# A change to a kernel

A Trainium2 kernel in raw Bass. Each change is traced through the code before it is run; then its result is given, and at the end why.

## The reference

~~~python
import numpy as np
import jax
import jax.numpy as jnp
def _softmax(x, axis=-1):
    return jax.nn.softmax(x, axis=axis)
def _gelu(x):
    return jax.nn.gelu(x, approximate=True)
def _silu(x):
    return jax.nn.silu(x)
def _sigmoid(x):
    return jax.nn.sigmoid(x)
def _layernorm(x, axis=-1, eps=1e-5):
    m = jnp.mean(x, axis=axis, keepdims=True)
    v = jnp.var(x, axis=axis, keepdims=True)
    return (x - m) / jnp.sqrt(v + eps)
def _scatter_add(tgt, idx, src, axis=0):
    return tgt.at[idx].add(src)
def _segment_sum(src, seg, n):
    return jax.ops.segment_sum(src, seg, n)
kernel_name = 'mk_adj_resnorm_d1_adj_256_fcae62'
def setup_inputs(seed: int = 0):
    np.random.seed(seed)
    _w = jnp.asarray
    def _rec_inputs():
        import jax
        import jax.numpy as jnp
        _gk = jax.random.key(seed)
        x = -0.0002928 + 1 * jax.random.normal(jax.random.fold_in(_gk, 1), (8, 2048, 256), jnp.float32)
        _a = jax.random.bernoulli(jax.random.fold_in(_gk, 2), 0.015625, (8, 2048, 2048))
        _a = jnp.logical_or(_a, jnp.swapaxes(_a, -1, -2))
        _a = jnp.logical_or(_a, jnp.eye(2048, dtype=bool))
        adj = _a.astype(jnp.int32)
        return x, adj
    x, adj = _rec_inputs()
    def _L0_gnn_setup():
        import jax, jax.numpy as jnp
        import numpy as np
        ALPHA = 0.2
        NEG_INF = -9000000000000000.0
        key = jax.random.key(seed)
        k1, k2, k3, k4 = jax.random.split(key, 4)
        B, N, D = (8, 2048, 256)
        h = jax.random.normal(k1, (B, N, D), dtype=jnp.float32)
        adj = jax.random.randint(k2, (B, N, N), 0, 2, dtype=jnp.int32)
        W = jax.random.normal(k3, (D, D), dtype=jnp.float32) * (1.0 / np.sqrt(D))
        a = jax.random.normal(k4, (2 * D, 1), dtype=jnp.float32) * 0.05
        return {'h': h, 'adj': adj, 'W': W, 'a': a}
    _L0_gnn_all = _L0_gnn_setup()
    _L0_gnn_in = {k: v for k, v in _L0_gnn_all.items() if k in ('W', 'a', )}
    del _L0_gnn_all
    return {
        "x": x,
        "adj": adj,
        "L0_gnn_W": _L0_gnn_in["W"],
        "L0_gnn_a": _L0_gnn_in["a"],
    }
def reference(x, adj, L0_gnn_W, L0_gnn_a):
    import jax
    import jax.numpy as jnp
    def _L0_gnn_ref(h, adj, W, a):
        import jax, jax.numpy as jnp
        import numpy as np
        ALPHA = 0.2
        NEG_INF = -9000000000000000.0
        Wh = jnp.einsum('bnd,od->bno', h, W)
        D = Wh.shape[-1]
        a1, a2 = (a[:D, 0], a[D:, 0])
        s1 = Wh @ a1
        s2 = Wh @ a2
        e = jax.nn.leaky_relu(s1[:, :, None] + s2[:, None, :], negative_slope=ALPHA)
        e = jnp.where(adj > 0, e, NEG_INF)
        attention = jax.nn.softmax(e, axis=-1)
        h_prime = jnp.einsum('bij,bjd->bid', attention, Wh)
        return h_prime
    x = _layernorm(x + _L0_gnn_ref(x, adj, L0_gnn_W, L0_gnn_a), axis=-1)
    return x
_drawn_inputs = setup_inputs
def setup_inputs(seed=0):
    import zlib
    import numpy as np
    out = dict(_drawn_inputs(seed))
    spreads = {}
    factors = {}
    for name, (base, spread) in spreads.items():
        noise = np.random.default_rng([zlib.crc32(name.encode()), seed]).standard_normal(out[name].shape)
        drawn = base * np.exp(spread * noise) if base else spread * noise
        out[name] = jnp.asarray(drawn.astype(out[name].dtype))
    for name, factor in factors.items():
        out[name] = (out[name] * factor).astype(out[name].dtype)
    return out
~~~

## The kernel

This version passes the check below. Parts that the changes do not touch are left out, as marked.

~~~python
import math
from contextlib import ExitStack
import concourse.bass as bass
from concourse import mybir
P = 128
ALPHA = 0.2
NEG_INF = -9.0e15
LN_EPS = 1e-5
SCORE_BOUND = 6.0
VAR_MIN, VAR_MAX = 1e-3, 256.0
XW_SCALE = 64.0
WH_SCALE = XW_SCALE * XW_SCALE
D_SCALE = 16.0
LOG_D = math.log(D_SCALE / WH_SCALE)
Q_SCALE = 64.0
LOG_Q = math.log(Q_SCALE)
Q_MIN = Q_SCALE * math.exp(-(1 - ALPHA) * SCORE_BOUND)
Q_MAX = Q_SCALE * math.exp((1 - ALPHA) * SCORE_BOUND)
ROUND_DOWN = 1 - 2.0 ** -11
ALU = mybir.AluOpType
ACT = mybir.ActivationFunctionType
F32 = mybir.dt.float32
# ... lines 23 to 27 left out
AX_X = mybir.AxisListType.X
QE, CE, DE = range(3)
NX = 3
S2, S1 = range(2)
class Count:
    def __init__(self):
        self.base, self.n = 0, 0
    def round(self, base):
        self.base, self.n = base, 0
    def add(self, k=1):
        self.n += k
        return self.base + self.n
def gat_kernel(nc, x, adj, W, a, out):
    B, N, D = x.shape
    KB = D // P
    NT = N // P
    R = 4
    GR = R * P
    GN = N // GR
    TQ = 4
    QC = TQ * P
    NM = NX + D
    D1 = D - 1
    PM = NX + D1
    NG = NM + 2
    STEPS = B * NT
    GROUPS = B * GN
    XS = 3
# ... lines 56 to 58 left out
    outf = out.rearrange("b n d -> (b n) d")
    s1_dram = nc.dram_tensor("s1_rows", [GROUPS, GR], F32, kind="Internal").ap()
    with ExitStack() as ctx:
        def sb(name, shape, dt=F32):
            return ctx.enter_context(nc.sbuf_tensor(name, shape, dt))
        def psum(name, shape, dt=F32):
            return ctx.enter_context(nc.psum_tensor(name, shape, dt))
        def sem(name):
            return ctx.enter_context(nc.semaphore(name))
# ... lines 68 to 79 left out
        xT = sb("xT", [P, 2, 2, KB, P], F16)
        yb = sb("yb", [P, 2, R, D])
        dj = sb("dj", [P, 2])
        qc = sb("qc", [P, STEPS, 2])
        words = sb("words", [P, STEPS, 2])
        down = sb("down", [P, 4, 2])
        rd = sb("rd", [P, 2])
        sums = sb("sums", [P, 2, R])
        nmu = sb("nmu", [P, 2, R])
        ssq = sb("ssq", [P, 2, R])
        ve = sb("ve", [P, 2, R])
        rs = sb("rs", [P, 2])
        nb = sb("nb", [P, 2])
        sq = sb("sq", [P, D])
        upper = sb("upper", [P, D])
        z = sb("z", [P, D])
        tot = sb("tot", [P, 2])
        code = sb("code", [P, 2, 2 * P], I32)
        bits = sb("bits", [P, 4], I32)
        consts = sb("consts", [P, 6])
        ok = sb("ok", [P, 2, R])
        all_ok = sb("all_ok", [P, 4])
        in_range = sb("in_range", [P, 2, STEPS, 2])
        verdict = sb("verdict", [P, 1], I32)
        ones = sb("ones", [P, P])
        zeros = sb("zeros", [P, R, 1])
        g_st = sb("g_st", [P, 16])
        spare = sb("spare", [P, 5])
        ps_c = psum("ps_c", [P, 512])
        ps_e = psum("ps_e", [P, 512])
        acc = [psum(f"acc{i}", [P, 512]) for i in range(2)]
        ps_x = [psum(f"ps_x{i}", [P, 512]) for i in range(2)]
        ps_w = [psum(f"ps_w{i}", [P, 512]) for i in range(2)]
        w_in = sem("w_in")
        ident_zero = sem("ident_zero")
        ident_ok = sem("ident_ok")
        wt_ps = sem("wt_ps")
        wt_ok = sem("wt_ok")
# ... lines 118 to 124 left out
        s1_in = [sem(f"s1_in{i}") for i in range(2)]
        stored = [sem(f"stored{i}") for i in range(2)]
        mask_ok = sem("mask_ok")
        folded = sem("folded")
# ... lines 129 to 138 left out
        ext_ok = sem("ext_ok")
        dj_ok = sem("dj_ok")
        hi_ok = sem("hi_ok")
        lo_ok = sem("lo_ok")
        acc_ps = sem("acc_ps")
        words_ok = sem("words_ok")
        y_ok = sem("y_ok")
        up_ok = sem("up_ok")
        z_ok = sem("z_ok")
        last_ok = sem("last_ok")
        wp_ok = sem("wp_ok")
        mean_ok = sem("mean_ok")
        sq_ok = sem("sq_ok")
        rs_ok = sem("rs_ok")
        o_ok = sem("o_ok")
        ok_all = sem("ok_all")
        ok_all_chain = sem("ok_all_chain")
        ok_ps = sem("ok_ps")
        verdict_ok = sem("verdict_ok")
        g_x_in = sem("g_x_in")
        g_xT_ps = sem("g_xT_ps")
        g_xT_ok = sem("g_xT_ok")
        g_wh_ps = sem("g_wh_ps")
        g_wh_ok = sem("g_wh_ok")
        g_s2_out = sem("g_s2_out")
        g_s2_in = sem("g_s2_in")
        g_adj_in = sem("g_adj_in")
        g_xr_in = sem("g_xr_in")
        g_mask_ok = sem("g_mask_ok")
        g_e_ok = sem("g_e_ok")
        g_p_ok = sem("g_p_ok")
        g_pT_ps = sem("g_pT_ps")
# ... lines 171 to 178 left out
        dve_chain = sem("dve_chain")
        pool_chain = sem("pool_chain")
        hi_chain = sem("hi_chain")
        U0, A0 = 2, 1
        wp = yb[:, 1].rearrange("p r d -> p (r d)")[:, 0:KB * PM].rearrange("p (k o) -> p k o", k=KB)
        g_x = xg[:, 0, 0]
        g_xT = s1r[:, 0, 0:KB * P].rearrange("p (k n) -> p k n", k=KB)
# ... lines 186 to 194 left out
        LOW, HIGH = 0, 1
# ... lines 196 to 200 left out
        HI, LO = 0, 1
# ... lines 202 to 214 left out
        def row_home(r):
            return r // R % 2, r % R, r % 2
        def x_home(X):
            if X == XS:
                return xr[:, 1], x_first, 16
            slot, turn = (X, 1) if X < XS else ((X - 1) % XS, (X - 1) // XS + 1)
            return xg[:, slot], x_in[slot], turn * 16
        def wait(eng, s, value):
            if not isinstance(value, int) or value > 0:
                eng.wait_ge(s, value)
        def run(group):
            for g in range(GROUPS):
                group(g // GN, g % GN // 2, g % 2, g // GN % 2)
        @block.sync
        def _(sp):
# ... lines 230 to 232 left out
            def known(*values):
                for value in values:
                    if not isinstance(value, int):
                        sp.compute_val(value)
            def x_rows(X):
                return xf[bass.ds(X * GR, GR), :].rearrange("(c p) d -> p c d", p=P)
            def load_quad(X, c, masks):
                src = adjf[bass.ds(X * GR, GR), c * QC:(c + 1) * QC].rearrange("(p r) j -> p r j", r=R)
                known(src.offset * 4, masks)
                wait(sp, mask_ok, masks)
                sp.dma_start(adj_q[:, c], src).then_inc(adj_in[c], 16)
            def load_x(X):
                home, signal, _ = x_home(X)
                if X > XS:
                    sp.wait_ge(xT_ps, (X - (3 if X > 6 else 4)) * 4 + 4)
                sp.dma_start(home, x_rows(X)).then_inc(signal, 16)
            for X in range(4):
# ... lines 250 to 255 left out
            def group(b, gp, gpar, par):
                G = b * GN + gp * 2 + gpar
                if G + 6 < GROUPS:
                    load_x(G + 6)
                if -1 <= G < GROUPS - 2:
                    src = s1_dram[bass.ds(G + 2, 1), :].broadcast_to([P, GR])
                    wait(sp, s1_out[gpar], 32 * b + 16 * gp + 32)
                    wait(sp, w_ok, G * 4 + 4)
                    sp.dma_start(s1r[:, gpar], src).then_inc(s1_in[gpar], 16)
                for c in range(4):
                    X, slot = (G + 2, 3) if c == 0 else (G + 3, c - 1)
                    if X < GROUPS:
                        load_quad(X, slot, G * 4 + c + 8)
                    if c == 1 and G < GROUPS - 1:
                        wait(sp, mean_ok, G * 4)
                        if G < 1:
                            sp.wait_ge(xT_ps, G * 4 + 16)
                        sp.dma_start(xr[:, (gpar + 1) % 2], x_rows(G + 1)).then_inc(xr_in[(gpar + 1) % 2], 16)
            group(-1, 1, 1, 1)
            run(group)
            def general():
                with sp.Fori(0, B) as b:
                    with sp.Fori(0, NT) as t:
                        k = b * NT + t
                        rows = xf[bass.ds(k * P, P), :]
                        known(k + 1, rows.offset * 4)
                        sp.wait_ge(g_xT_ps, k + 1)
                        sp.dma_start(g_x, rows).then_inc(g_x_in, 16)
                    row = g_s2_dram[bass.ds(b, 1), :]
                    known((b + 1) * NT + 1, row.offset * 4)
                    sp.wait_ge(g_wh_ok, (b + 1) * NT + 1)
                    with nc.allow_non_contiguous_dma("one word of a partition and tile"):
                        sp.dma_start(row.rearrange("o (t p) -> p (o t)", p=P), g_wh[:, :, NM + S2]).then_inc(g_s2_out, 16)
                    known((b + 1) * 16)
                    sp.wait_ge(g_s2_out, (b + 1) * 16)
                    sp.dma_start(g_s2, row.broadcast_to([P, N])).then_inc(g_s2_in, 16)
                    with sp.Fori(0, NT) as t:
                        k = b * NT + t
                        rows, arows, orows = xf[bass.ds(k * P, P), :], adjf[bass.ds(k * P, P), :], outf[bass.ds(k * P, P), :]
                        known(k + 1, rows.offset * 4, arows.offset * 4, orows.offset * 4)
                        sp.wait_ge(g_mask_ok, k + 1)
                        sp.dma_start(g_adj, arows).then_inc(g_adj_in, 16)
                        sp.wait_ge(g_res_ok, k + 1)
                        sp.dma_start(g_xr, rows).then_inc(g_xr_in, 16)
                        sp.wait_ge(g_y_ok, k + 1)
                        sp.dma_start(orows, g_out).then_inc(g_stored, 16)
                sp.wait_ge(g_stored, B * NT * 16 + 16)
            sp.wait_ge(verdict_ok, 1)
            with sp.If(sp.value_load(verdict[0:1, 0:1], min_val=0, max_val=1) != 0):
                general()
        @block.gpsimd
        def _(pool):
            nc.gpsimd.memset(ident[:], 0.0).then_inc(ident_zero, 1)
            pool.wait_ge(ident_zero, 1)
            nc.gpsimd.affine_select(out=ident[:], in_=ident[:], compare_op=ALU.not_equal, fill=1.0, base=0,
                                    pattern=[[-1, P]], channel_multiplier=1).then_inc(ident_ok, 1)
            pool.wait_ge(consts_ok, 14)
            K = 3
            def four_words(X):
                wait(pool, ext_ok, X * 4 + 4)
                four = qc[:, bass.ds(X * 4, 4), :]
                nc.gpsimd.tensor_tensor(word_half[:, bass.ds(X * 4, 4), :, HIGH], four,
                                        down[:], ALU.mult).then_inc(hi_chain, 1)
                wait(pool, hi_chain, X + 1)
                nc.gpsimd.tensor_tensor(word_half[:, bass.ds(X * 4, 4), :, LOW], four,
                                        word_half[:, bass.ds(X * 4, 4), :, HIGH],
                                        ALU.subtract).then_inc(words_ok, 1)
            def group(b, gp, gpar, par):
                for c in range(4):
                    at = At(b, gp, gpar, c, par)
                    if c == 2 and at.proj:
                        four_words(at.G + 4)
                    slot, row, i = row_home(at.s)
                    s = at.s
                    if c == 0:
                        wait(pool, xr_in[slot], 32 * b + 16 * gp + 16)
                        wait(pool, stored[slot], 32 * b + 16 * gp + 16)
                        nc.gpsimd.tensor_tensor(yb[:, slot, :, D1:D], xr[:, slot, :, D1:D], zeros[:], ALU.add).then_inc(last_ok, 1)
                    wait(pool, y_ok, s + 1 + U0)
                    nc.gpsimd.tensor_tensor(tot[:, i:i + 1], sums[:, slot, row:row + 1], xr[:, slot, row, D1:D],
                                            ALU.add).then_inc(pool_chain, 1)
                    wait(pool, last_ok, at.G + 1)
                    wait(pool, pool_chain, s * K + 1)
                    nc.gpsimd.tensor_tensor(nmu[:, slot, row:row + 1], tot[:, i:i + 1], consts[:, 2:3],
                                            ALU.mult).then_inc(mean_ok, 1)
                    wait(pool, sq_ok, s + 1)
                    nc.gpsimd.tensor_scalar(ve[:, slot, row:row + 1], ssq[:, slot, row:row + 1], 1.0 / D, LN_EPS,
                                            ALU.mult, ALU.add).then_inc(pool_chain, 1)
                    wait(pool, o_ok, s - 1)
                    wait(pool, pool_chain, s * K + 2)
                    nc.gpsimd.tensor_tensor(rs[:, i:i + 1], ve[:, slot, row:row + 1], consts[:, 1:2], ALU.pow).then_inc(pool_chain, 1)
                    wait(pool, mean_ok, s + 1)
                    wait(pool, pool_chain, s * K + 3)
                    nc.gpsimd.tensor_tensor(nb[:, i:i + 1], nmu[:, slot, row:row + 1], rs[:, i:i + 1],
                                            ALU.mult).then_inc(rs_ok, 1)
            for X in range(GN):
                four_words(X)
            run(group)
        @block.tensor
        def _(pe):
            pe.wait_ge(ident_ok, 1)
            pe.wait_ge(w_in, 32)
            for kb in range(KB):
                for ob in range(KB):
                    mm = pe.transpose(acc[0][:, kb * D + ob * P:kb * D + (ob + 1) * P],
                                      w_sb[:, ob, kb * P:(kb + 1) * P], ident[:])
            mm.then_inc(acc_ps, A0)
            for kb in range(KB):
# ... lines 364 to 367 left out
            PARTS = ((0, 0), (1, 0), (0, 1))
            def x_tile(n):
                home, signal, value = x_home(n // R)
                if n % R == 0:
                    pe.wait_ge(signal, value)
                for kb in range(KB):
                    mm = pe.transpose(ps_x[n % 2][:, kb * P:(kb + 1) * P], home[:, n % R, kb * P:(kb + 1) * P], ident[:])
                mm.then_inc(xT_ps, 1)
            def project(i):
                for kb in range(KB):
                    for xp, wp in PARTS:
                        mm = pe.matmul(ps_w[i][:, 0:PM], xT[:, i, xp, kb, :], wt_hl[:, wp, kb, :],
                                       start=(kb == 0 and xp + wp == 0), stop=(kb == KB - 1 and wp == 1))
                mm.then_inc(wh_ps, 1)
# ... lines 382 to 395 left out
            def first_batch():
                x_tile(0)
                x_tile(1)
                pe.wait_ge(wt_lo_ok, 1)
                for n in range(NT):
                    pe.wait_ge(xT_ok, n + 1)
                    if n + 2 <= NT:
                        x_tile(n + 2)
                    wait(pe, lo_ok, n - 1)
                    project(n % 2)
                    if n == 5:
                        pe.wait_ge(words_ok, 1)
                        for i in range(TQ):
                            mm = pe.transpose(acc[0][:, i * P:(i + 1) * P], words[:, i, 0:1].broadcast_to([P, P]), ident[:])
                        mm.then_inc(row_ps, 1)
                        code_pair(0, 0, 0)
                    if n == 10:
                        code_pair(1, 1, 2)
            first_batch()
            def group(b, gp, gpar, par):
                for c in range(4):
                    at = At(b, gp, gpar, c, par)
                    s, G, n, m = at.s, at.G, at.s + 16, at.s + 4
                    if at.split and c % 2 == 0 and s > 0:
                        code_pair(G * 2 + 2 + c // 2, c // 2, m)
                    if at.xpose or at.proj:
                        pe.wait_ge(xT_ok, n + 1)
                    if at.xpose:
                        x_tile(n + 1)
                    if at.proj:
                        pe.wait_ge(lo_ok, n - 1)
                        project(c % 2)
                    wait(pe, z_ok, s - 1)
                    for q in range(4):
                        if s == 0 and q == 3:
                            code_pair(2, 0, 4)
                        if c == 0:
                            pe.wait_ge(w_ok, G * 4 + q + 1)
                            pe.wait_ge(lo_ok, b * NT + q * TQ + TQ)
                        mm = aggregate(c, gpar, par, range(q * TQ, q * TQ + TQ))
                    mm.then_inc(acc_ps, 1)
            run(group)
            pe.wait_ge(ok_all, 1)
            pe.matmul(ps_w[0][:, 0:1], ones[:], all_ok[:, 2:3], start=True, stop=True).then_inc(ok_ps, 1)
            def general():
                with pe.Fori(0, B) as b:
                    with pe.Fori(0, NT) as t:
                        k = b * NT + t
                        pe.wait_ge(g_x_in, (k + 1) * 16)
                        for kb in range(KB):
                            mm = pe.transpose(ps_x[0][:, kb * P:(kb + 1) * P], g_x[:, kb * P:(kb + 1) * P], ident[:])
                        mm.then_inc(g_xT_ps, 1)
                        pe.wait_ge(g_xT_ok, k + 1)
                        pe.wait_ge(g_wh_ok, k + 1)
                        for kb in range(KB):
                            mm = pe.matmul(ps_w[0][:, 0:NG], g_xT[:, kb, :], wt[:, kb, :],
                                           start=(kb == 0), stop=(kb == KB - 1))
                        mm.then_inc(g_wh_ps, 1)
                    with pe.Fori(0, NT) as t:
                        k = b * NT + t
                        pe.wait_ge(g_p_ok, k + 1)
                        for j in range(NT):
                            mm = pe.transpose(g_ps_t[j // TQ][:, j % TQ * P:(j % TQ + 1) * P],
                                              g_e[:, j * P:(j + 1) * P], ident[:])
                        mm.then_inc(g_pT_ps, 1)
                        pe.wait_ge(g_pT_ok, k + 1)
                        pe.wait_ge(g_res_ok, k + 1)
                        for j in range(NT):
                            mm = pe.matmul(ps_x[0][:, 0:D], g_pT[:, j, :], g_wh[:, j, NX:NM],
                                           start=(j == 0), stop=(j == NT - 1))
                        mm.then_inc(g_o_ps, 1)
# ... lines 467 to 470 left out
        def _(act):
            act.wait_ge(consts_ok, 14)
            nc.scalar.activation(spare[:, 0:1], consts[:, 0:1], ACT.Exp)
            act.wait_ge(wt_ps, 1)
            nc.scalar.activation(wt[:, :, NX:NM], acc[0][:, 0:KB * D].rearrange("p (k o) -> p k o", k=KB), ACT.Copy)
            sc12 = acc[1][:, 0:2 * KB].rearrange("p (k o) -> p k o", k=KB)
# ... lines 477 to 479 left out
            def x_high(n):
                act.wait_ge(xT_ps, n + 1)
                wait(act, wh_ps, n - 1)
                nc.scalar.activation(xT[:, n % 2, 0], ps_x[n % 2][:, 0:KB * P].rearrange("p (k o) -> p k o", k=KB),
                                     ACT.Copy, scale=XW_SCALE).then_inc(xT_hi_ok, 1)
            def values(n):
                i, bank = n % 2, ps_w[n % 2]
                act.wait_ge(wh_ps, n + 1)
                wait(act, lo_ok, n - 1)
                nc.scalar.activation(dj[:, i:i + 1], bank[:, DE:DE + 1], ACT.Exp,
                                     scale=1 / WH_SCALE, bias=consts[:, 3:4]).then_inc(dj_ok, 1)
                nc.scalar.activation(qc[:, n], bank[:, QE:CE + 1],
                                     ACT.Exp, scale=1 / WH_SCALE, bias=consts[:, 4:5]).then_inc(ext_ok, 1)
                act.wait_ge(dj_ok, n + 1)
                nc.scalar.activation(v[:, n // NT % 2, n % NT, HI], bank[:, NX:NX + D], ACT.Identity,
                                     scale=dj[:, i:i + 1]).then_inc(hi_ok, 1)
            def store_row(X):
                act.wait_ge(words_ok, X + 1)
                with nc.allow_non_contiguous_dma("512 words"):
                    act.dma_start(s1_dram[bass.ds(X, 1), :].rearrange("o (c p) -> p (o c)", p=P),
                                  words[:, bass.ds(X * 4, 4), 0]).then_inc(s1_out[X % 2], 16)
            def mask_quad(q):
                slot = q % TQ
                act.wait_ge(adj_in[slot], (q // TQ + 1) * 16)
                wait(act, code_ok, (q - TQ) // 2 + 1)
                act.wait_ge(mask_ok, q)
                nc.scalar.activation(
                    bytes_of[:, slot * QC * R:(slot + 1) * QC * R].rearrange("p (j r) -> p r j", r=R),
                    adj_q[:, slot], ACT.Sign, bias=consts[:, 5:6]).then_inc(mask_ok, 1)
            x_high(0)
            act.wait_ge(wt_ok, 1)
            act.wait_ge(wp_ok, 1)
            nc.scalar.activation(wt_hl[:, 0], wp, ACT.Copy, scale=XW_SCALE).then_inc(wt_hi_ok, 1)
            x_high(1)
            def upper_half(r):
                act.wait_ge(acc_ps, r + 1 + A0)
                wait(act, z_ok, r)
                nc.scalar.activation(upper[:], acc[r % 2][:, D:2 * D], ACT.Copy).then_inc(up_ok, 1)
            def squares(r):
                slot, row, i = row_home(r)
                act.wait_ge(mean_ok, r + 1)
                wait(act, sq_ok, r)
                nc.scalar.activation(sq[:], yb[:, slot, row], ACT.Square, bias=nmu[:, slot, row:row + 1],
                                     accum_out=ssq[:, slot, row:row + 1]).then_inc(sq_ok, 1)
            def normalise(r):
                slot, row, i = row_home(r)
                act.wait_ge(rs_ok, r + 1)
                nc.scalar.activation(yb[:, slot, row], yb[:, slot, row], ACT.Identity,
                                     bias=nb[:, i:i + 1], scale=rs[:, i:i + 1]).then_inc(o_ok, 1)
                if row == 3:
                    act.wait_ge(o_ok, r + 1)
                    act.dma_start(outf[bass.ds(r // R * GR, GR), :].rearrange("(c p) d -> p c d", p=P),
                                  yb[:, slot]).then_inc(stored[slot], 16)
            def first_batch():
                for n in range(NT):
                    if n + 2 <= NT:
                        x_high(n + 2)
                    values(n)
                    if n == 5:
                        act.wait_ge(row_ps, 1)
                        nc.scalar.activation(s1r[:, 0], acc[0][:], ACT.Copy).then_inc(s1_in[0], 16)
                    if n in (8, 12):
                        store_row(n // 4 - 1)
                    if n in (5, 8, 12, 14, 15):
                        mask_quad((5, 8, 12, 14, 15).index(n) + 2)
            first_batch()
            def group(b, gp, gpar, par):
                for c in range(4):
                    at = At(b, gp, gpar, c, par)
                    s, n = at.s, at.s + 16
                    if s > 0:
                        upper_half(s - 1)
                    if at.xpose:
                        x_high(n + 1)
                    if c == 1 and at.s1_out:
                        wait(act, s1_in[1 - gpar], 32 * b + 16 * gp + 16 * ((gpar + 1) // 2) + 16)
                        store_row(at.G + 3)
                    if at.proj:
                        values(n)
                    if at.mask:
                        mask_quad(s + 7)
                    if s > 1:
                        normalise(s - 2)
                    if s > 0:
                        squares(s - 1)
            run(group)
            upper_half(STEPS - 1)
            normalise(STEPS - 2)
            squares(STEPS - 1)
            normalise(STEPS - 1)
            for i in range(2):
                act.wait_ge(stored[i], GROUPS // 2 * 16 + 16)
            def general():
                with act.Fori(0, B * NT) as k:
                    act.wait_ge(g_e_ok, k + 1)
                    nc.scalar.activation(g_e, g_e, ACT.Exp, bias=g_st[:, 1:2],
                                         accum_out=g_st[:, 2:3]).then_inc(g_p_ok, 1)
                    act.wait_ge(g_var_ok, k + 1)
                    nc.scalar.activation(g_st[:, 12:13], g_st[:, 11:12], ACT.Sqrt).then_inc(g_std_ok, 1)
            act.wait_ge(verdict_ok, 1)
            with act.If(act.value_load(verdict[0:1, 0:1], min_val=0, max_val=1) != 0):
                general()
        @block.vector
        def _(dve):
            nc.vector.memset(consts[:, 0:1], LN_EPS).then_inc(consts_ok, 1)
            nc.vector.memset(consts[:, 1:2], -0.5).then_inc(consts_ok, 1)
            nc.vector.memset(consts[:, 2:3], -1.0 / D).then_inc(consts_ok, 1)
            nc.vector.memset(consts[:, 3:4], LOG_D).then_inc(consts_ok, 1)
            nc.vector.memset(consts[:, 4:5], LOG_Q).then_inc(consts_ok, 1)
            nc.vector.memset(down[:], ROUND_DOWN).then_inc(consts_ok, 1)
            nc.vector.memset(zeros[:], 0.0).then_inc(consts_ok, 1)
            nc.vector.memset(consts[:, 5:6], -0.5).then_inc(consts_ok, 1)
            nc.vector.memset(bits[:, 0:1].bitcast(U8), 1).then_inc(consts_ok, 1)
            for k in range(1, 4):
                nc.vector.memset(bits[:, k:k + 1], k).then_inc(consts_ok, 1)
            for i in range(2):
                nc.vector.memset(ps_w[i][:, PM:PM + 1], WH_SCALE).then_inc(consts_ok, 1)
            nc.vector.memset(ok[:], 1.0).then_inc(stored[0], 16)
            nc.vector.memset(spare[:, 1:2], 0.0).then_inc(stored[1], 16)
            nc.vector.memset(spare[:, 2:3], 0.0).then_inc(y_ok, U0)
            nc.vector.memset(spare[:, 4:5], 0.0).then_inc(s1_out[0], 16)
            chain = Count()
            def link(ins):
                ins.then_inc(dve_chain, 1)
                return chain.add()
            def x_low(n):
                dve.wait_ge(xT_hi_ok, n + 1)
                nc.vector.scalar_tensor_tensor(out=xT[:, n % 2, 1],
                                               in0=ps_x[n % 2][:, 0:KB * P].rearrange("p (k o) -> p k o", k=KB),
                                               scalar=XW_SCALE, in1=xT[:, n % 2, 0],
                                               op0=ALU.mult, op1=ALU.subtract).then_inc(xT_ok, 1)
            def value_low(n):
                i, vt = n % 2, v[:, n // NT % 2, n % NT]
                dve.wait_ge(hi_ok, n + 1)
                nc.vector.scalar_tensor_tensor(out=vt[:, LO], in0=ps_w[i][:, NX:NX + D],
                                               scalar=dj[:, i:i + 1], in1=vt[:, HI],
                                               op0=ALU.mult, op1=ALU.subtract).then_inc(lo_ok, 1)
            dve.wait_ge(wt_ok, 1)
            nc.vector.tensor_scalar(wp[:, :, 0:NX], wt[:, :, 0:NX], 1.0, None, ALU.mult)
# ... lines 619 to 623 left out
            nc.vector.scalar_tensor_tensor(out=wt_hl[:, 1], in0=wp, scalar=XW_SCALE, in1=wt_hl[:, 0],
                                           op0=ALU.mult, op1=ALU.subtract).then_inc(wt_lo_ok, 1)
            x_low(1)
            class Finish:
                def __init__(self, at, back=1):
                    last = at.c - back
                    self.on = at.after_first
                    self.slot, self.c = (at.gpar, last) if last >= 0 else (1 - at.gpar, 3)
                    self.at, self.k, self.i = at, at.s - back + 1, self.c % 2
                def halves(self):
                    dve.wait_ge(up_ok, self.k)
                    nc.vector.tensor_tensor(z[:], acc[self.i][:, 0:D], upper[:], ALU.add).then_inc(z_ok, 1)
                def divisor(self):
                    dve.wait_ge(z_ok, self.k)
                    self.rd = link(nc.vector.reciprocal(rd[:, self.i:self.i + 1], z[:, D1:D]))
                def residual(self):
                    i, at = self.i, self.at
                    if self.c == 0:
                        wait(dve, xr_in[self.slot], 32 * at.b + 16 * at.gp + 16)
                        wait(dve, stored[self.slot], 32 * at.b + 16 * at.gp + 16)
                    wait(dve, dve_chain, self.rd)
                    nc.vector.scalar_tensor_tensor(out=yb[:, self.slot, self.c, 0:D1], in0=z[:, 0:D1],
                                                   scalar=rd[:, i:i + 1], in1=xr[:, self.slot, self.c, 0:D1],
                                                   op0=ALU.mult, op1=ALU.add,
                                                   accum_out=sums[:, self.slot, self.c:self.c + 1]).then_inc(y_ok, 1)
            def check(r):
                slot, row, i = row_home(r)
                if row < 3:
                    return
                dve.wait_ge(rs_ok, r + 1)
                nc.vector.scalar_tensor_tensor(out=ok[:, 0], in0=ve[:, slot], scalar=VAR_MIN, in1=ok[:, 0],
                                               op0=ALU.is_gt, op1=ALU.mult)
                nc.vector.scalar_tensor_tensor(out=ok[:, 1], in0=ve[:, slot], scalar=VAR_MAX, in1=ok[:, 1],
                                               op0=ALU.is_lt, op1=ALU.mult)
            def first_mask(slot):
                dve.wait_ge(adj_in[slot], 16)
                nc.vector.tensor_scalar(
                    bytes_of[:, slot * QC * R:(slot + 1) * QC * R].rearrange("p (j r) -> p r j", r=R),
                    adj_q[:, slot], 0, 1.0, ALU.is_gt, ALU.mult).then_inc(mask_ok, 1)
            def fold(pair, half):
                wait(dve, mask_ok, pair * 2 + 2)
                nc.vector.scalar_tensor_tensor(out=quarters[:, half, 0::2], in0=quarters[:, half, 1::2],
                                               scalar=bits[:, 1:2], in1=quarters[:, half, 0::2],
                                               op0=ALU.logical_shift_left, op1=ALU.bitwise_or).then_inc(folded, 1)
            def pack(pair, half):
                wait(dve, folded, pair + 1)
                wait(dve, codeT_ps, pair - 1)
                nc.vector.scalar_tensor_tensor(out=code[:, half], in0=quarters[:, half, 2],
                                               scalar=bits[:, 2:3], in1=quarters[:, half, 0],
                                               op0=ALU.logical_shift_left, op1=ALU.bitwise_or).then_inc(code_ok, 1)
            def unpack(c, pair, m):
                wait(dve, codeT_ps, pair + 1)
                wait(dve, w_ok, m)
                for i in range(2):
                    k = c % 2 * 2 + i
                    if k == 0:
                        last = nc.vector.tensor_scalar(edge_words[:, i], codeT[:, c // 2], bits[:, 0:1], None,
                                                       ALU.bitwise_and)
                    else:
                        last = nc.vector.tensor_scalar(edge_words[:, i], codeT[:, c // 2], bits[:, k:k + 1], bits[:, 0:1],
                                                       ALU.logical_shift_right, ALU.bitwise_and)
                last.then_inc(edges_ok, 1)
            def weights(c, m, slot, first):
                wait(dve, edges_ok, m + 1)
                wait(dve, words_ok, first + c + 1)
                for j in range(TQ):
                    last = nc.vector.scalar_tensor_tensor(out=w[:, slot, c * TQ + j], in0=s1r[:, slot],
                                                          scalar=words[:, (first + c) * TQ + j, 1:2],
                                                          in1=edge_bytes[:, j * GR:(j + 1) * GR],
                                                          op0=ALU.max, op1=ALU.mult)
                last.then_inc(w_ok, 1)
            def first_quad(q):
                unpack(q, q // 2, q)
                dve.wait_ge(s1_in[0], 16)
                weights(q, q, 0, 0)
            def first_batch():
                for n in range(NT):
                    if n + 2 <= NT:
                        x_low(n + 2)
                    value_low(n)
                    if n == 2:
                        first_mask(0)
                    if n == 4:
                        first_mask(1)
                        fold(0, 0)
                        pack(0, 0)
                    if n == 9:
                        fold(1, 1)
                        pack(1, 1)
                    if n == 15:
                        fold(2, 0)
                        pack(2, 0)
                    if n in (5, 8, 12, 15):
                        first_quad((5, 8, 12, 15).index(n))
            first_batch()
            def group(b, gp, gpar, par):
                for c in range(4):
                    at = At(b, gp, gpar, c, par)
                    s, n, m = at.s, at.s + 16, at.s + 4
                    rows = Finish(at)
                    pair = at.G * 2 + (c + 5) // 2
                    if at.fold:
                        fold(pair, pair % 2)
                    if rows.on:
                        rows.halves()
                    if at.xpose:
                        x_low(n + 1)
                    if rows.on:
                        rows.divisor()
                    if at.fold:
                        pack(pair, pair % 2)
                    if rows.on:
                        rows.residual()
                    if at.split:
                        unpack(c, at.G * 2 + 2 + c // 2, m)
                    if s > 2:
                        check(s - 3)
                    if at.split:
                        if c == 0:
                            wait(dve, s1_in[1 - gpar], 32 * b + 16 * gp + 16 * ((gpar + 1) // 2) + 16)
                        weights(c, m, 1 - gpar, (at.G + 1) // GN * GN)
                    if at.proj:
                        value_low(n)
            run(group)
            rows = Finish(At(B - 1, 1, 1, 3, 1), back=0)
            rows.halves()
            rows.divisor()
            rows.residual()
            check(STEPS - 1)
            flat = [in_range[:, i].rearrange("p s c -> p (s c)") for i in range(2)]
            nc.vector.memset(ones[:], 1.0).then_inc(ok_all_chain, 1)
            nc.vector.tensor_scalar(in_range[:, 0], qc[:], Q_MAX, None, ALU.is_lt).then_inc(ok_all_chain, 1)
            dve.wait_ge(ok_all_chain, 2)
            nc.vector.scalar_tensor_tensor(out=in_range[:, 1], in0=qc[:], scalar=Q_MIN, in1=in_range[:, 0],
                                           op0=ALU.is_gt, op1=ALU.mult).then_inc(ok_all_chain, 1)
            dve.wait_ge(ok_all_chain, 3)
            nc.vector.tensor_reduce(all_ok[:, 0:1], flat[1], AX_X, ALU.min).then_inc(ok_all_chain, 1)
            nc.vector.tensor_reduce(all_ok[:, 1:2], ok[:].rearrange("p k r -> p (k r)"), AX_X, ALU.min)\
              .then_inc(ok_all_chain, 1)
            dve.wait_ge(ok_all_chain, 5)
            nc.vector.tensor_tensor(all_ok[:, 2:3], all_ok[:, 0:1], all_ok[:, 1:2], ALU.mult).then_inc(ok_all, 1)
            dve.wait_ge(ok_ps, 1)
            nc.vector.tensor_scalar(verdict[:], ps_w[0][:, 0:1], P - 0.5, None, ALU.is_lt).then_inc(verdict_ok, 1)
            def general():
                CH = 11
                for i in range(2):
                    dve.wait_ge(stored[i], GROUPS // 2 * 16 + 16)
                for i, free in enumerate((g_xT_ps, g_wh_ok, g_mask_ok, g_res_ok)):
                    nc.vector.memset(g_st[:, i:i + 1], 0.0).then_inc(free, 1)
                nc.vector.memset(g_st[:, 4:5], 0.0).then_inc(g_stored, 16)
                with dve.Fori(0, B) as b:
                    with dve.Fori(0, NT) as t:
                        k = b * NT + t
                        dve.wait_ge(g_xT_ps, k + 2)
                        nc.vector.tensor_copy(g_xT, ps_x[0][:, 0:KB * P].rearrange("p (k o) -> p k o", k=KB))\
                          .then_inc(g_xT_ok, 1)
                        dve.wait_ge(g_wh_ps, k + 1)
                        nc.vector.tensor_copy(g_wh[:, bass.ds(t, 1), :].rearrange("p o d -> p (o d)"), ps_w[0][:, 0:NG])\
                          .then_inc(g_wh_ok, 1)
                    with dve.Fori(0, NT) as t:
                        k = b * NT + t
                        n = [0]
                        def link(ins):
                            n[0] += 1
                            ins.then_inc(g_chain, 1)
                            dve.wait_ge(g_chain, k * CH + n[0])
                        s1 = g_wh[:, bass.ds(t, 1), NM + S1:NM + S1 + 1].rearrange("p o d -> p (o d)")
                        dve.wait_ge(g_adj_in, (k + 1) * 16)
                        dve.wait_ge(g_s2_in, (b + 1) * 16)
                        nc.vector.tensor_scalar(g_m, g_adj, 0, None, ALU.is_gt).then_inc(g_mask_ok, 1)
                        link(nc.vector.tensor_scalar(g_e, g_s2, s1, None, ALU.add))
                        link(nc.vector.scalar_tensor_tensor(out=g_e, in0=g_e, scalar=ALPHA, in1=g_e,
                                                            op0=ALU.mult, op1=ALU.max))
                        dve.wait_ge(g_mask_ok, k + 2)
                        link(nc.vector.tensor_tensor(g_e, g_e, g_m, ALU.mult))
                        link(nc.vector.tensor_scalar(g_m, g_m, -1.0, -NEG_INF, ALU.add, ALU.mult))
                        link(nc.vector.tensor_tensor(g_e, g_e, g_m, ALU.add))
                        link(nc.vector.tensor_reduce(g_st[:, 0:1], g_e, AX_X, ALU.max))
                        nc.vector.tensor_scalar(g_st[:, 1:2], g_st[:, 0:1], -1.0, None, ALU.mult).then_inc(g_e_ok, 1)
                        dve.wait_ge(g_pT_ps, k + 1)
                        for j in range(NT // TQ):
                            cp = nc.vector.tensor_copy(g_pT[:, j * TQ:(j + 1) * TQ].rearrange("p t q -> p (t q)"),
                                                       g_ps_t[j][:])
                        cp.then_inc(g_pT_ok, 1)
                        dve.wait_ge(g_p_ok, k + 1)
                        link(nc.vector.reciprocal(g_st[:, 3:4], g_st[:, 2:3]))
                        dve.wait_ge(g_o_ps, k + 1)
                        dve.wait_ge(g_xr_in, (k + 1) * 16)
                        nc.vector.scalar_tensor_tensor(out=g_y, in0=ps_x[0][:, 0:D], scalar=g_st[:, 3:4], in1=g_xr,
                                                       op0=ALU.mult, op1=ALU.add, accum_out=g_st[:, 4:5])\
                          .then_inc(g_res_ok, 1)
                        dve.wait_ge(g_res_ok, k + 2)
                        link(nc.vector.tensor_scalar(g_st[:, 10:11], g_st[:, 4:5], 1.0 / D, None, ALU.mult))
                        link(nc.vector.tensor_scalar(g_y, g_y, g_st[:, 10:11], None, ALU.subtract))
                        link(nc.vector.scalar_tensor_tensor(out=g_sq, in0=g_y, scalar=1.0 / D, in1=g_y,
                                                            op0=ALU.mult, op1=ALU.mult, accum_out=g_st[:, 5:6]))
                        nc.vector.tensor_scalar(g_st[:, 11:12], g_st[:, 5:6], LN_EPS, None, ALU.add).then_inc(g_var_ok, 1)
                        dve.wait_ge(g_std_ok, k + 1)
                        link(nc.vector.reciprocal(g_st[:, 13:14], g_st[:, 12:13]))
                        dve.wait_ge(g_stored, k * 16 + 16)
                        nc.vector.tensor_scalar(g_out, g_y, g_st[:, 13:14], None, ALU.mult).then_inc(g_y_ok, 1)
                        assert n[0] == CH, n
            dve.wait_ge(verdict_ok, 1)
            with dve.If(dve.value_load(verdict[0:1, 0:1], min_val=0, max_val=1) != 0):
                general()
_INS = ["x", "adj", "L0_gnn_W", "L0_gnn_a"]
def kernel(**inputs):
# ... lines 831 to 836 left out
    for name in _INS:
        arr = _np.ascontiguousarray(inputs[name])
        arrays[f"in_{name}"] = arr
        args.append(nc.dram_tensor(f"in_{name}", arr.shape, _mybir.dt.from_np(arr.dtype), kind="ExternalInput").ap())
    y = nc.dram_tensor("out_y", arrays["in_x"].shape, F32, kind="ExternalOutput").ap()
# ... lines 842 to 845 left out
~~~

## The check

Each version is built for the chip and then run in the instruction-level simulator with its race detector on. The run must end, and the outputs must be finite and agree with the reference within bounds. A version can fail by a data race, a semaphore race, a deadlock, NaN or inf, wrong values, a read of memory that it has not written, or a refusal by the build. The simulator fills memory that was never written with NaN and refuses most reads of bytes that still belong to an earlier tile.

## Change 1, to the kernel above

~~~diff
--- before.py
+++ after.py
@@ -102,6 +102,8 @@
         in_range = sb("in_range", [P, 2, STEPS, 2])
         verdict = sb("verdict", [P, 1], I32)
         ones = sb("ones", [P, P])
+        st = sb("st", [P, 6])
+        mv = sb("mv", [P, 2])
         zeros = sb("zeros", [P, R, 1])
         g_st = sb("g_st", [P, 16])
         spare = sb("spare", [P, 5])
@@ -148,6 +150,9 @@
         last_ok = sem("last_ok")
         wp_ok = sem("wp_ok")
         mean_ok = sem("mean_ok")
+        var_ok = sem("var_ok")
+        last_st = sem("last_st")
+        last_mv = sem("last_mv")
         sq_ok = sem("sq_ok")
         rs_ok = sem("rs_ok")
         o_ok = sem("o_ok")
@@ -310,7 +315,7 @@
             nc.gpsimd.affine_select(out=ident[:], in_=ident[:], compare_op=ALU.not_equal, fill=1.0, base=0,
                                     pattern=[[-1, P]], channel_multiplier=1).then_inc(ident_ok, 1)
             pool.wait_ge(consts_ok, 14)
-            K = 3
+            K = 2
             def four_words(X):
                 wait(pool, ext_ok, X * 4 + 4)
                 four = qc[:, bass.ds(X * 4, 4), :]
@@ -331,6 +336,9 @@
                         wait(pool, xr_in[slot], 32 * b + 16 * gp + 16)
                         wait(pool, stored[slot], 32 * b + 16 * gp + 16)
                         nc.gpsimd.tensor_tensor(yb[:, slot, :, D1:D], xr[:, slot, :, D1:D], zeros[:], ALU.add).then_inc(last_ok, 1)
+                    if s == STEPS - 1:
+                        last_row(slot, row, i)
+                        return
                     wait(pool, y_ok, s + 1 + U0)
                     nc.gpsimd.tensor_tensor(tot[:, i:i + 1], sums[:, slot, row:row + 1], xr[:, slot, row, D1:D],
                                             ALU.add).then_inc(pool_chain, 1)
@@ -340,14 +348,27 @@
                                             ALU.mult).then_inc(mean_ok, 1)
                     wait(pool, sq_ok, s + 1)
                     nc.gpsimd.tensor_scalar(ve[:, slot, row:row + 1], ssq[:, slot, row:row + 1], 1.0 / D, LN_EPS,
-                                            ALU.mult, ALU.add).then_inc(pool_chain, 1)
+                                            ALU.mult, ALU.add).then_inc(var_ok, 1)
                     wait(pool, o_ok, s - 1)
-                    wait(pool, pool_chain, s * K + 2)
+                    wait(pool, var_ok, s + 1)
                     nc.gpsimd.tensor_tensor(rs[:, i:i + 1], ve[:, slot, row:row + 1], consts[:, 1:2], ALU.pow).then_inc(pool_chain, 1)
                     wait(pool, mean_ok, s + 1)
-                    wait(pool, pool_chain, s * K + 3)
+                    wait(pool, pool_chain, s * K + 2)
                     nc.gpsimd.tensor_tensor(nb[:, i:i + 1], nmu[:, slot, row:row + 1], rs[:, i:i + 1],
                                             ALU.mult).then_inc(rs_ok, 1)
+            def last_row(slot, row, i):
+                pool.wait_ge(last_mv, 1)
+                nc.gpsimd.tensor_scalar(ve[:, slot, row:row + 1], mv[:, 1:2], 1.0, LN_EPS,
+                                        ALU.mult, ALU.add).then_inc(var_ok, 1)
+                pool.wait_ge(o_ok, STEPS - 2)
+                nc.gpsimd.tensor_scalar(nmu[:, slot, row:row + 1], mv[:, 0:1], -1.0, 0.0,
+                                        ALU.mult, ALU.add).then_inc(mean_ok, 1)
+                pool.wait_ge(var_ok, STEPS)
+                nc.gpsimd.tensor_tensor(rs[:, i:i + 1], ve[:, slot, row:row + 1], consts[:, 1:2], ALU.pow).then_inc(pool_chain, 1)
+                pool.wait_ge(mean_ok, STEPS)
+                pool.wait_ge(pool_chain, (STEPS - 1) * K + 1)
+                nc.gpsimd.tensor_tensor(nb[:, i:i + 1], nmu[:, slot, row:row + 1], rs[:, i:i + 1],
+                                        ALU.mult).then_inc(rs_ok, 1)
             for X in range(GN):
                 four_words(X)
             run(group)
@@ -521,6 +542,10 @@
                 wait(act, sq_ok, r)
                 nc.scalar.activation(sq[:], yb[:, slot, row], ACT.Square, bias=nmu[:, slot, row:row + 1],
                                      accum_out=ssq[:, slot, row:row + 1]).then_inc(sq_ok, 1)
+            def store_rows(r, lo, hi):
+                slot = r // R % 2
+                act.dma_start(outf[bass.ds((r + lo) * P, (hi - lo) * P), :].rearrange("(c p) d -> p c d", p=P),
+                              yb[:, slot, lo:hi]).then_inc(stored[slot], 16)
             def normalise(r):
                 slot, row, i = row_home(r)
                 act.wait_ge(rs_ok, r + 1)
@@ -528,8 +553,10 @@
                                      bias=nb[:, i:i + 1], scale=rs[:, i:i + 1]).then_inc(o_ok, 1)
                 if row == 3:
                     act.wait_ge(o_ok, r + 1)
-                    act.dma_start(outf[bass.ds(r // R * GR, GR), :].rearrange("(c p) d -> p c d", p=P),
-                                  yb[:, slot]).then_inc(stored[slot], 16)
+                    if r == STEPS - 1:
+                        store_rows(r - 3, 3, R)
+                    else:
+                        store_rows(r - 3, 0, R)
             def first_batch():
                 for n in range(NT):
                     if n + 2 <= NT:
@@ -565,10 +592,11 @@
             run(group)
             upper_half(STEPS - 1)
             normalise(STEPS - 2)
-            squares(STEPS - 1)
+            act.wait_ge(o_ok, STEPS - 1)
+            store_rows(STEPS - R, 0, R - 1)
             normalise(STEPS - 1)
-            for i in range(2):
-                act.wait_ge(stored[i], GROUPS // 2 * 16 + 16)
+            act.wait_ge(stored[0], GROUPS // 2 * 16 + 16)
+            act.wait_ge(stored[1], GROUPS // 2 * 16 + 32)
             def general():
                 with act.Fori(0, B * NT) as k:
                     act.wait_ge(g_e_ok, k + 1)
@@ -650,7 +678,7 @@
                 slot, row, i = row_home(r)
                 if row < 3:
                     return
-                dve.wait_ge(rs_ok, r + 1)
+                dve.wait_ge(var_ok, r + 1)
                 nc.vector.scalar_tensor_tensor(out=ok[:, 0], in0=ve[:, slot], scalar=VAR_MIN, in1=ok[:, 0],
                                                op0=ALU.is_gt, op1=ALU.mult)
                 nc.vector.scalar_tensor_tensor(out=ok[:, 1], in0=ve[:, slot], scalar=VAR_MAX, in1=ok[:, 1],
@@ -716,11 +744,22 @@
                     if n in (5, 8, 12, 15):
                         first_quad((5, 8, 12, 15).index(n))
             first_batch()
+            def scores():
+                flat = [in_range[:, i].rearrange("p s c -> p (s c)") for i in range(2)]
+                nc.vector.memset(ones[:], 1.0).then_inc(ok_all_chain, 1)
+                nc.vector.tensor_scalar(in_range[:, 0], qc[:], Q_MAX, None, ALU.is_lt).then_inc(ok_all_chain, 1)
+                dve.wait_ge(ok_all_chain, 2)
+                nc.vector.scalar_tensor_tensor(out=in_range[:, 1], in0=qc[:], scalar=Q_MIN, in1=in_range[:, 0],
+                                               op0=ALU.is_gt, op1=ALU.mult).then_inc(ok_all_chain, 1)
+                dve.wait_ge(ok_all_chain, 3)
+                nc.vector.tensor_reduce(all_ok[:, 0:1], flat[1], AX_X, ALU.min).then_inc(ok_all_chain, 1)
             def group(b, gp, gpar, par):
                 for c in range(4):
                     at = At(b, gp, gpar, c, par)
                     s, n, m = at.s, at.s + 16, at.s + 4
                     rows = Finish(at)
+                    if s == STEPS - 2:
+                        scores()
                     pair = at.G * 2 + (c + 5) // 2
                     if at.fold:
                         fold(pair, pair % 2)
@@ -749,15 +788,12 @@
             rows.halves()
             rows.divisor()
             rows.residual()
+            dve.wait_ge(y_ok, STEPS + U0)
+            dve.wait_ge(last_ok, GROUPS)
+            nc.vector.bn_stats(st[:], yb[:, rows.slot, rows.c]).then_inc(last_st, 1)
+            dve.wait_ge(last_st, 1)
+            nc.vector.bn_aggr(mv[:], st[:]).then_inc(last_mv, 1)
             check(STEPS - 1)
-            flat = [in_range[:, i].rearrange("p s c -> p (s c)") for i in range(2)]
-            nc.vector.memset(ones[:], 1.0).then_inc(ok_all_chain, 1)
-            nc.vector.tensor_scalar(in_range[:, 0], qc[:], Q_MAX, None, ALU.is_lt).then_inc(ok_all_chain, 1)
-            dve.wait_ge(ok_all_chain, 2)
-            nc.vector.scalar_tensor_tensor(out=in_range[:, 1], in0=qc[:], scalar=Q_MIN, in1=in_range[:, 0],
-                                           op0=ALU.is_gt, op1=ALU.mult).then_inc(ok_all_chain, 1)
-            dve.wait_ge(ok_all_chain, 3)
-            nc.vector.tensor_reduce(all_ok[:, 0:1], flat[1], AX_X, ALU.min).then_inc(ok_all_chain, 1)
             nc.vector.tensor_reduce(all_ok[:, 1:2], ok[:].rearrange("p k r -> p (k r)"), AX_X, ALU.min)\
               .then_inc(ok_all_chain, 1)
             dve.wait_ge(ok_all_chain, 5)
@@ -767,7 +803,7 @@
             def general():
                 CH = 11
                 for i in range(2):
-                    dve.wait_ge(stored[i], GROUPS // 2 * 16 + 16)
+                    dve.wait_ge(stored[i], GROUPS // 2 * 16 + 16 + 16 * i)
                 for i, free in enumerate((g_xT_ps, g_wh_ok, g_mask_ok, g_res_ok)):
                     nc.vector.memset(g_st[:, i:i + 1], 0.0).then_inc(free, 1)
                 nc.vector.memset(g_st[:, 4:5], 0.0).then_inc(g_stored, 16)
~~~

### Trace

1. The diff, hunk by hunk.
- New SBUF tiles `st` [P,6] and `mv` [P,2]. New semaphores `var_ok`, `last_st`, `last_mv`.
- Pool `K` goes from 3 to 2. The `ve` write now increments `var_ok`, and the pow waits on `var_ok`.
- Step 127 on Pool goes to `last_row`, which reads `mv` and writes `ve`, `nmu`, `rs`, `nb`.
- ACT gains `store_rows`. The last group is stored in two DMAs on `stored[1]`, and `squares(STEPS-1)` is dropped. Final waits are 272 and 288.
- `check` waits on `var_ok` instead of `rs_ok`.
- The score checks (`ones`, `in_range`, `all_ok[:,0:1]`, `ok_all_chain` 1 to 4) move into `scores()`, called at s = 126.
- The DVE tail gains `bn_stats`/`bn_aggr`. Between `check` and the reduce of `ok`, the score block is gone.
- General path waits `stored[i]` at 272 + 16i.

2. Pool counts. STEPS = 8·16 = 128 and GROUPS = 32. Each normal step adds two to `pool_chain` (`tot`, `rs`). Step 0 waits for 1 after `tot` and 2 before `nb`. Step 60 waits for 121 and 122. After step 126 the count is 254; `last_row` adds one at the pow and waits for `(STEPS - 1) * K + 1` = 255. `var_ok` is s+1 after step s and 128 at the end. `mean_ok` reaches 128. The counts agree.

3. Does the `return` in `group` skip needed work? s = 127 is c = 3 of G = 31, the last trip. `last_ok` was incremented at c = 0, and `four_words` belongs to c = 2. Nothing after it in that function is lost.

4. Is the last row's input complete for `bn_stats`? `Finish(..., back=0)` gives slot 1, c 3. Columns 0:255 come from `residual`, and `y_ok` ends at 128 + 2 = 130, equal to `STEPS + U0`. Column 255 comes from Pool, with `last_ok` 32 = `GROUPS`. Both waits stand before `bn_stats`. The read is 256 fp32 in SBUF, and `st` is 6 wide. `bn_aggr` waits for `last_st`. Mean is negated into `nmu` and variance plus `LN_EPS` goes to `ve`, the same quantities that the squares path produced. The Trainium skill does not say more about these two instructions' operand limits.

5. Are old readers of the `last_row` targets finished? `rs[:,1]` and `nb[:,1]` were last used by `normalise(125)`; `pool.wait_ge(o_ok, STEPS - 2)` = 126 covers it. `nmu[1,3]` was read by `squares(119)`, covered by Pool's earlier `sq_ok` 120 wait. `ve[1,3]` was read by `check(119)` at DVE step 122. DVE increments `last_mv` much later, with many waits on its own results in between, and Pool waits for `last_mv`. These accesses are ordered.

6. Deadlock around the tail? DVE needs `up_ok` 128. ACT issues `upper_half(127)` before `normalise(126)`. Pool's step 126 needs `sq_ok` 127, from `squares(126)` in the last trip. DVE then gives `last_mv`, Pool gives `var_ok` 128 and `rs_ok` 128, and ACT's `normalise(127)` runs. `check(127)` waits for `var_ok` 128, which Pool gives without needing anything from DVE after `last_mv`. No cycle appears. `sq_ok` stops at 127, and no wait asks for 128.

7. Split store. `store_rows(124, 0, 3)` takes slot 31 % 2 = 1, rows 0 to 2, after `o_ok` 127. The second takes row 3 after `o_ok` 128; `normalise(127)` writes only `yb[:,1,3]`, disjoint from the first DMA's source. `stored[1]` is 16 + 15·16 = 256 before both, which is the largest wait of the group loop, and 288 after both. Two DMAs in flight share the semaphore, and the Trainium skill's DMA page warns that only a full count identifies landed data. The only later waits ask for 288, the full sum. `stored[0]` ends at 16 + 256 = 272. This closes.

8. Does `scores()` at s = 126 read finished `qc`? In G = 30, `weights` waits for `words_ok` with first = 28 and c = 3, so 32. Pool's `four_words(31)` waited for `ext_ok` 128 first. All 128 entries are therefore complete and visible to DVE. `ones` and `in_range` are their own tiles; possible views lie in left-out lines and are not guessed at. Inside, the chained waits for 2 and 3 guard `in_range[:,0]` and `in_range[:,1]`.

9. What did the removed `rs_ok` wait in `check` carry? The operands read are `ve` (now `var_ok` r+1, with all four rows counted) and `ok`, which DVE alone writes. DVE's overwriting of `yb` and `sums` is guarded by `stored[slot]` at c = 0: for G = 31 it is 256, after the slot's previous store. No protection is lost there.

10. What did the moved block carry at its old place? The old tail was `check(127)`, memset, `tensor_scalar`, `dve.wait_ge(ok_all_chain, 2)`, an stt, `dve.wait_ge(ok_all_chain, 3)`, a reduce, then the reduce of `ok`. Completions of instructions queued behind `check` were awaited before `ok` was read. The new tail is:
`check(STEPS - 1)`
`nc.vector.tensor_reduce(all_ok[:, 1:2], ok[:]...)`
r = 127 has row 3, so `check` does not return early. It waits for `var_ok` 128 and issues two `scalar_tensor_tensor` writes, `out=ok[:, 0]` and `out=ok[:, 1]`, neither with a `then_inc`. The very next DVE instruction reads all of `ok`.

11. Does anything close that pair? `var_ok` is awaited before the writes. `ok_all_chain` 5 is awaited after the read. `last_st` and `last_mv` precede both. The same queue alone does not close it: the Trainium skill's VectorE page says the pipeline drain does not make a same-engine read-after-write safe with no semaphore, and reports stale reads. Elsewhere this code puts a wait between such pairs (`folded` before `pack`, `dve_chain` before `residual`, `last_st` before `bn_aggr`). The write of `ok[:, 1]` directly before the reduce is unordered with it, and `ok[:, 0]` has only one instruction in between. On schedule or not, no edge exists.

12. Do earlier `check` calls have this hazard? `check(123)` reads `ok` written at step 122, with `z_ok` and `dve_chain` waits between. The two writes inside one call touch different halves. Only the tail is exposed.

13. Weighing: arithmetic, counts, stores and waits elsewhere hold. The one fault is the read of `ok` straight after its unawaited writes, present in every run of the straight-line tail. The race detector is expected to report it as a data race on `ok`. Values would probably still be right in the simulator, so wrong output is not the first expected failure.

Verdict before the run: it fails with a data race (chance of passing: 5 in 100).

### Result

The version failed with a data race.

~~~text
RaceCondition: Single-core race (core 0)
READ(ok) without proper synchronization with prior op WRITE(ok) which is DVE instruction #1629, but this READ is only synchronized with DVE instructions through #1628.
Prior Instruction I-14631 : DVE TensorScalarPtr wait:S[var_ok]>=128 out=[dt.float32@ok_set:[[8, 128], [1, 4]]] in=[dt.float32@ve_set+4:[[8, 128], [1, 4]], 0.001, dt.float32@ok_set:[[8, 128], [1, 4]]] op0=AluOpType.is_gt reverse0=False op1=AluOpType.mult reverse1=False apply_transpose=False is_tensor_scalar_addr=False is_scalar_tensor_tensor=True is_tensor_tensor_scan=False negate_second_output=False 
Current Instruction I-14633 : DVE TensorReduce out=[dt.float32@all_ok_set+1:[[4, 128], [1, 1]]] in=[dt.float32@ok_set:[[8, 128], [1, 8]]] op=AluOpType.min axis=AxisListType.X  update:S[ok_all_chain]++1
Prior Instruction Traceback:
  File 
~~~

## Trying a fix

Step 10 found this fault. The READ(ok) is the reduce I-14633; the named WRITE(ok), DVE #1629, is I-14631, the `is_gt` write of `ok[:, 0]`. Synchronisation ends at #1628. The repair needs a completed wait covering both writes before the reduce.

~~~diff
--- before.py
+++ after.py
@@ -682,5 +682,5 @@
                 nc.vector.scalar_tensor_tensor(out=ok[:, 0], in0=ve[:, slot], scalar=VAR_MIN, in1=ok[:, 0],
                                                op0=ALU.is_gt, op1=ALU.mult)
-                nc.vector.scalar_tensor_tensor(out=ok[:, 1], in0=ve[:, slot], scalar=VAR_MAX, in1=ok[:, 1],
+                return nc.vector.scalar_tensor_tensor(out=ok[:, 1], in0=ve[:, slot], scalar=VAR_MAX, in1=ok[:, 1],
                                                op0=ALU.is_lt, op1=ALU.mult)
             def first_mask(slot):
@@ -794,8 +794,9 @@
             dve.wait_ge(last_st, 1)
             nc.vector.bn_aggr(mv[:], st[:]).then_inc(last_mv, 1)
-            check(STEPS - 1)
+            check(STEPS - 1).then_inc(ok_all_chain, 1)
+            dve.wait_ge(ok_all_chain, 5)
             nc.vector.tensor_reduce(all_ok[:, 1:2], ok[:].rearrange("p k r -> p (k r)"), AX_X, ALU.min)\
               .then_inc(ok_all_chain, 1)
-            dve.wait_ge(ok_all_chain, 5)
+            dve.wait_ge(ok_all_chain, 6)
             nc.vector.tensor_tensor(all_ok[:, 2:3], all_ok[:, 0:1], all_ok[:, 1:2], ALU.mult).then_inc(ok_all, 1)
             dve.wait_ge(ok_ps, 1)
~~~

`scores()` raises `ok_all_chain` to 4, the last write of `check(127)` to 5 and the reduce of `ok` to 6, so both waits are reachable. The DVE finishes in order, as `last.then_inc` in `weights` already assumes, so the increment on `ok[:, 1]` also covers `ok[:, 0]`. A wrong count would deadlock. What remains is a fault in the verdict or in the last stores that this race hid, which seems unlikely. Chance of passing: 92 in 100.

The patched version passed the check.

The run confirms that the wait for 5 orders both writes of `ok` before the reduce; the patched version was not run on a chip. This is a cure, with no needed order missing and none added beyond it. The moved `scores()`, `last_row` and the split store all stay. The forecast's "A wrong count would deadlock" is too broad: a wait set too high deadlocks, but one set too low can leave the race. No other printed place needs the mend.

## Why change 1 failed

The deciding rule is in the Trainium skill's VectorE page: same-engine order does not make a read after write safe. Before the change, the score block's awaited increments, issued behind `check(STEPS - 1)`, supplied that order. The page says that one intervening DVE op removes the staleness, so the named pair alone is likely harmless on a chip. The `ok[:, 1]` pair has none, so the verdict could omit the last group's upper variance bound.

The trace in hindsight. The verdict before the run was right. Steps 10 and 11 decided it and hold: they set the old tail's waits beside the new one and found no increment on either `ok` write.

Recounted and confirmed: `pool_chain` 254 then 255, `y_ok` 130, `stored[1]` 256 before the two last stores and 288 after, `words_ok` 32.

Step 11 stressed the `ok[:, 1]` write, while the message names `ok[:, 0]`. The step listed both.

Step 8 rests on the left-out `At` for the trip in which `at.split` holds. The patched version keeps the `scores()` move, the split store and `last_row`. Its pass supports steps 2 to 9 for the simulator only, and no run tested those hunks one by one.

To carry over. When a block of chained instructions is moved away from between a write and a later read of the same bytes on one engine, such as the Vector engine here, check whether its waits were the only thing ordering that pair. Look for writes with no increment just before the gap.
